# A change to a kernel

A Trainium2 kernel in raw Bass. Each change is traced through the code before it is run; then its result is given, and at the end why.

## The inputs

From the reference program:

~~~python
kernel_name = 'mk_flamingo_gated_d2_seqx_r4_393e32'
~~~

The reference program's inputs, by name, type and shape:

~~~text
x: float32 [2, 512, 256]
ctx_1024: float32 [2, 1024, 256]
mask_BxS2_ff1: float32 [2, 1024]
mask_BxS2_ik0: int32 [2, 1024]
g_xattn: float32 [2]
g_ffn: float32 [2]
L0_xattn_cos: float32 [1024, 32]
L0_xattn_sin: float32 [1024, 32]
L0_xattn_ln_lat_g: float32 [256]
L0_xattn_ln_lat_b: float32 [256]
L0_xattn_ln_ctx_g: float32 [256]
L0_xattn_ln_ctx_b: float32 [256]
L0_xattn_Wq: float32 [256, 1024]
L0_xattn_Wkv: float32 [256, 2048]
L0_xattn_Wo: float32 [1024, 256]
L0_xattn_bo: float32 [256]
L0_ffn_clip_x: float32 [1]
L0_ffn_clip_down: float32 [1]
L0_ffn_w_gate: float32 [704, 256]
L0_ffn_w_up: float32 [704, 256]
L0_ffn_w_down: float32 [256, 704]
L1_xattn_Wq: float32 [256, 256]
L1_xattn_bq: float32 [256]
L1_xattn_Wk: float32 [256, 256]
L1_xattn_bk: float32 [256]
L1_xattn_Wv: float32 [256, 256]
L1_xattn_bv: float32 [256]
L1_xattn_Wo: float32 [256, 256]
L1_xattn_bo: float32 [256]
L1_ffn_kernel: float32 [256, 256]
L1_ffn_bias: float32 [256]
L1_ffn_a: float32 [256, 16]
L1_ffn_b: float32 [16, 256]
~~~

## The kernel

This version passes the check below. Parts that the changes do not touch are left out, as marked.

~~~python
from contextlib import ExitStack
import concourse.bass as bass
from concourse import mybir
F32 = mybir.dt.float32
F32R = mybir.dt.float32r
BF16 = mybir.dt.bfloat16
I32 = mybir.dt.int32
ALU = mybir.AluOpType
ACT = mybir.ActivationFunctionType
AX = mybir.AxisListType
ABSMAX = bass.bass_isa.ReduceOp.absmax
P = 128
D = 256
KC = D // P
NB = 2
S = 512
SK = 1024
QT = S // P
KT = SK // P
NT = NB * QT
# ... lines 21 to 40 left out
def f32(ap):
    return ap.bitcast(F32)
class Steps:
    def __init__(self, engine, semaphore):
        self.engine, self.semaphore, self.count = engine, semaphore, 0
    def step(self, instruction):
        instruction.then_inc(self.semaphore, 1)
        self.count += 1
        return self.count
    def done(self, count=None):
        self.engine.wait_ge(self.semaphore, self.count if count is None else count)
# ... lines 52 to 54 left out
def largest_magnitude(dve, steps, out, least, x):
    steps.step(dve.tensor_reduce(out, x, AX.X, ALU.max))
    steps.link(dve.tensor_reduce(least, x, AX.X, ALU.min))
    steps.link(dve.scalar_tensor_tensor(out=out, in0=least, scalar=-1.0, in1=out, op0=ALU.mult, op1=ALU.max))
def allocate(nc, ctx, tag):
    def sb(name, shape, dt=F32):
        return ctx.enter_context(nc.sbuf_tensor(f"{tag}_{name}", shape, dt))
    def ps(name, shape, dt=F32):
        return ctx.enter_context(nc.psum_tensor(f"{tag}_{name}", shape, dt))
    def sem(name):
        return ctx.enter_context(nc.semaphore(f"{tag}_{name}"))
# ... lines 66 to 80 left out
def prepare(nc, A, K):
    with ExitStack() as ctx:
# ... lines 83 to 116 left out
        s_bias, s_bias_out = sem("bias"), sem("bias_out")
# ... lines 118 to 133 left out
        def _(sp):
            for half in range(2):
                t = slice(half * CT // 2, (half + 1) * CT // 2)
                sp.dma_start(ctx_rows[:, t, :], A["ctx"][half].rearrange("(t p) d -> p t d", p=P)) \
                    .then_inc(s_load["ctx"], 16)
            for b in range(NB):
                sp.dma_start(K["x"][:, b * QT:(b + 1) * QT, :], A["x"][b].rearrange("(t p) d -> p t d", p=P)) \
# ... lines 141 to 144 left out
            sp.wait_ge(s_bias, 1)
            for h in range(4):
                for row, part in enumerate((bias_hi, bias_lo)):
                    sp.dma_start(K["key_bias"][:, row, h, :], f32(part)).then_inc(s_bias_out, 16)
# ... lines 149 to 158 left out
        def _(act):
# ... lines 160 to 179 left out
            for c, (kind, index) in enumerate(chunks):
# ... lines 181 to 191 left out
                else:
                    if kind == "lat" and index == (0, 0):
                        act.wait_ge(s_bias, 1)
# ... lines 195 to 215 left out
        def _(dve):
# ... lines 217 to 242 left out
            dve.tensor_tensor(bias_lo, bias, f32(bias_hi), ALU.subtract).then_inc(s_bias, 1)
# ... lines 244 to 306 left out
def attend_rotary(nc, A, K, W):
    with ExitStack() as ctx:
# ... lines 309 to 313 left out
        keys = [[sb(f"keys{b}{h}", [P, SK], F32R) for h in range(2)] for b in range(2)]
# ... lines 315 to 329 left out
        scores = [ps(f"scores{i}", [P, 2 * S]) for i in range(2)]
# ... lines 331 to 339 left out
        s_scores, s_exp, s_clip = sem("scores"), sem("exp"), sem("clip")
# ... lines 341 to 346 left out
        def each_section(engine, section):
            for b in range(NB):
                section(0, b, True)
            with engine.Fori(1, PAIRS - 1) as pair:
# ... lines 351 to 359 left out
        def _(sp):
# ... lines 361 to 365 left out
            def spread_queries(n, parity):
                sp.wait_ge(s_qs, n + 1)
                for h in range(2):
                    rows = slice(h * DH0, (h + 1) * DH0)
                    for src, dst in ((qs_hi, q_hi), (qs_lo, q_lo)):
                        for half in range(2):
                            sp.dma_start(f32(dst[parity][h][half * DH0:(half + 1) * DH0, :]), f32(src[rows, :])) \
                                .then_inc(s_qdma, 16)
            def spread_keys(n, parity, c):
                pos = slice(c * S, (c + 1) * S)
                sp.wait_ge(s_ks, 2 * n + c + 1)
                for h in range(2):
                    rows = slice(h * DH0, (h + 1) * DH0)
                    for half, src in enumerate((k_hi, k_lo)):
                        sp.dma_start(f32(keys[parity][h][half * DH0:(half + 1) * DH0, pos]), f32(src[rows, pos])) \
# ... lines 381 to 407 left out
        def _(pe):
# ... lines 409 to 430 left out
            def score(n, b, kt):
                u = KT * n + kt
                pe.wait_ge(s_exp, u + 1)
                for h in range(2):
                    k_tile = keys[b][h][:, kt * P:(kt + 1) * P]
                    out = scores[kt % 2][:, h * S:(h + 1) * S]
# ... lines 437 to 482 left out
        def _(act):
# ... lines 484 to 512 left out
            def section(pair, b, more):
                n = 2 * pair + b
                for kt in range(KT):
# ... lines 516 to 522 left out
                    act.activation(probs[kt % 4][:, :], scores[kt % 2][:, :], ACT.Exp, scale=DH0 ** -0.5) \
# ... lines 524 to 554 left out
        def _(dve):
# ... lines 556 to 587 left out
            def invert(n, part):
                dve.wait_ge(s_den, n + 2)
                half = slice(part * S // 2, (part + 1) * S // 2)
                if part == 0:
                    dve.wait_ge(s_norm, n + 1)
                dve.reciprocal(rden[:, half], den[:, half]).then_inc(s_rden, 1)
# ... lines 594 to 644 left out
def load_feed_weights(engine, A, W):
    for i, w in enumerate((A["w_gate"], A["w_up"])):
        engine.dma_start(W["rows"][i][:, 0:FT - 1, :], w[0:(FT - 1) * P, :].rearrange("(t p) d -> p t d", p=P)) \
            .then_inc(W["s_w"][i], 16)
        engine.dma_start(W["rows"][i][0:FLAST, FT - 1, :], w[(FT - 1) * P:FF, :]).then_inc(W["s_w"][i], 16)
# ... lines 650 to 685 left out
        def _(sp):
            sp.dma_start(w[:, :, :], A["wo"].rearrange("(i p) n -> p i n", p=P)).then_inc(s_w, 16)
            for i in range(4):
                at = slice(i * TOK // 4, (i + 1) * TOK // 4)
                sp.dma_start(rows_t[:, :, at], K["attended_t"].rearrange("(i p) t -> p i t", p=P)[:, :, at]) \
                    .then_inc(s_rows[i], 16)
            sp.dma_start(W["rows"][2][:, :, :], A["w_down"].rearrange("(o p) i -> p o i", p=P)) \
                .then_inc(W["s_w"][2], 16)
            sp.dma_start(bo[:, :], A["bo"].partition_broadcast(P)).then_inc(s_bo, 16)
        @block.tensor
        def _(pe):
            pe.wait_ge(s_w, 16)
            for t in range(NT):
                pe.wait_ge(s_rows[t // 2], 16)
                for i in range(INNER // P):
                    mm = pe.matmul(mm_ps[t][:, :], rows_t[:, i, t * P:(t + 1) * P], w[:, i, :],
                                   start=i == 0, stop=i == INNER // P - 1)
                mm.then_inc(s_mm, 1)
        @block.vector
        def _(dve):
            quantise_weights(dve, Steps(dve, s_dve), W)
            dve.wait_ge(s_bo, 16)
            for t in range(NT):
                dve.wait_ge(s_mm, t + 1)
                if t >= 2:
                    dve.wait_ge(s_out, t - 1)
                dve.tensor_tensor(part[:, t % 2, :], mm_ps[t][:, :], bo[:, :], ALU.add).then_inc(s_part, 1)
                dve.wait_ge(s_part, t + 1)
                dve.scalar_tensor_tensor(out=K["x"][:, t, :], in0=part[:, t % 2, :], scalar=K["gates"][:, 0:1],
                                         in1=K["x"][:, t, :], op0=ALU.mult, op1=ALU.add).then_inc(s_out, 1)
MAX_ROWS = 96
SPLIT_PARTS = (("keys_hi", "queries_hi"), ("keys_hi", "queries_lo"), ("keys_lo", "queries_hi"),
               ("keys_lo", "queries_lo"))
MASKED_INITS = 12
MAX_INITS = 2
def masked_tiles(nc, ctx):
    sb, ps, sem = allocate(nc, ctx, "mk")
    M = {"keys": [sb(f"keys{b}", [P, 4, SK], F32R) for b in range(2)],
         "queries": [sb(f"queries{b}", [P, 4, S], F32R) for b in range(2)],
         "max_queries": [sb(f"max_queries{b}", [MAX_ROWS, 4, S], F32R) for b in range(2)],
         "values": [sb(f"values{b}", [P, KT, 4, 2, DH1]) for b in range(2)],
         "s_init": sem("init"), "s_bias": sem("bias"), "s_max_init": sem("max_init"),
         "s_keys": [[sem(f"keys{b}{i}") for i in range(2)] for b in range(2)],
         "s_max_keys": [[sem(f"max_keys{b}{i}") for i in range(2)] for b in range(2)]}
    return M
def masked_constants(pool, M, which):
    parts = []
    for b in range(NB):
        parts += [(M["max_queries"][b][64:MAX_ROWS, :, :], 0.0), (M["keys"][b][64:P, :, :], 0.0),
                  (M["max_queries"][b][64:66, :, :], 1.0), (M["keys"][b][96:98, :, :], 1.0),
                  (M["queries"][b][64:P, :, :], 0.0), (M["queries"][b][64:66, :, :], 1.0)]
    for i in which:
        part, value = parts[i]
        pool.memset(f32(part), value).then_inc(M["s_init"], 1)
        pool.wait_ge(M["s_init"], i + 1)
def head_rows(K, name, quad):
    return K[name].rearrange("(g h d) s -> d g h s", h=4, d=DH1)[:, quad]
def load_keys(engine, K, tile, semaphore, quad, b, i):
    for row, (k, _) in enumerate(SPLIT_PARTS):
        engine.dma_start(f32(tile[row * DH1:(row + 1) * DH1, :, i * S:(i + 1) * S]),
                         head_rows(K, k, quad)[:, :, b * SK + i * S:b * SK + (i + 1) * S]).then_inc(semaphore, 16)
def load_queries(engine, K, tile, semaphore, quad, b):
# ... lines 748 to 759 stand in the diff
        w_int, w_scale = W["int"], W["scale"]
        gate_t = sb("gate_t", [P, KC, FT * P], BF16)
        up_t = sb("up_t", [P, KC, FT * P], BF16)
        down_t = sb("down_t", [P, FT, D], BF16)
        down_scale = sb("down_scale", [P, D])
        diag = sb("diag", [P, KC, P])
        ident_bf = sb("ident_bf", [P, P], BF16)
        x_norm = sb("x_norm", [P, NT, D])
        x_int = sb("x_int", [P, NT, D], BF16)
        x_t = sb("x_t", [P, KC, TOK], BF16)
        silu = sb("silu", [P, 2, S])
        hidden = sb("hidden", [P, FT, TOK])
        h_int = sb("h_int", [P, FT, TOK], BF16)
        magnitude = sb("magnitude", [P, 2, S])
        h_max = sb("h_max", [P, FT * NB])
        stats = sb("stats", [P, NT, 6])
        mv = sb("mv", [P, NT, 2])
        rstd = sb("rstd", [P, NT])
        small = sb("small", [P, 12])
        row_scale = sb("row_scale", [P, 2, FT])
        part = sb("part", [P, 2, D])
        tr = [ps(f"tr{i}", [P, 2 * S], BF16) for i in range(2)]
        gu = [[ps(f"gu{i}{j}", [P, S]) for j in range(2)] for i in range(2)]
        mm_ps = [ps(f"mm{i}", [P, D]) for i in range(2)]
        s_dve, s_var, s_std = sem("dve"), sem("var"), sem("std")
        s_ident, s_xint, s_hint = sem("ident"), sem("xint"), sem("hint")
        s_tr, s_evac, s_diag, s_bcast = sem("tr"), sem("evac"), sem("diag"), sem("bcast")
        s_sig, s_abs, s_hmax = sem("sig"), sem("abs"), sem("hmax")
        s_amax, s_all = sem("amax"), sem("all")
        s_scaled, s_gate, s_up, s_silu, s_hidden = sem("scaled"), sem("gate"), sem("up"), sem("silu"), sem("hidden")
        s_mm, s_part, s_out, s_zero = sem("mm"), sem("part"), sem("out"), sem("zero")
        SIG, XMAX, XSC, XINV, HMAX, HSC, HINV, OSC = range(0, 8)
        w_chunks = [("gate", t) for t in range(0, FT, 2)] + [("up", t) for t in range(0, FT, 2)] \
            + [("down", t) for t in range(0, FT, 2)]
        x_chunks = [("x", (k, b)) for k in range(KC) for b in range(NB)]
        chunks = w_chunks + x_chunks
        def rows_of(t):
            return P if t < FT - 1 else FLAST
# ... lines 798 to 805 stand in the diff
                pool.memset(part, 0.0).then_inc(s_zero, 1)
                pool.wait_ge(s_zero, i + 1)
            for n, dst in enumerate((XMAX, HMAX)):
                masked_constants(pool, M, range(n * MASKED_INITS // 2, (n + 1) * MASKED_INITS // 2))
                pool.wait_ge(s_amax, n + 1)
                pool.partition_all_reduce(small[:, dst:dst + 1], small[:, 8 + n:9 + n], P, ABSMAX).then_inc(s_all, 1)
                pool.wait_ge(s_all, n + 1)
        @block.scalar
        def _(act):
            act.wait_ge(s_var, 1)
            act.activation(rstd[:, :], rstd[:, :], ACT.Sqrt).then_inc(s_std, 1)
            act.activation(small[:, 10:12], K["clips"][:, :], ACT.Sigmoid).then_inc(s_sig, 1)
            for c in range(len(chunks)):
                kind, index = chunks[c]
                act.wait_ge(s_tr, c + 1)
                if kind in ("gate", "up"):
                    dst = (gate_t if kind == "gate" else up_t)[:, :, index * P:(index + 2) * P]
                    src = tr[c % 2][:, 0:4 * P].rearrange("p (k t) -> p k t", k=KC)
                elif kind == "down":
                    dst = down_t[:, index:index + 2, :].rearrange("p t d -> p (t d)")
                    src = tr[c % 2][:, 0:4 * P]
                else:
                    k, b = index
                    dst, src = x_t[:, k, b * S:(b + 1) * S], tr[c % 2][:, 0:S]
                act.activation(dst, src, ACT.Copy).then_inc(s_evac, 1)
            act.wait_ge(s_scaled, 1)
            def magnitude_of(j):
                t, b = j // NB, j % NB
                r = slice(0, rows_of(t))
                act.wait_ge(s_hidden, j + 1)
                if j >= 2:
                    act.wait_ge(s_hmax, j - 1)
                act.activation(magnitude[r, b, :], hidden[r, t, b * S:(b + 1) * S], ACT.Abs).then_inc(s_abs, 1)
            for t in range(FT):
                for b in range(NB):
                    j = NB * t + b
                    r = slice(0, rows_of(t))
                    act.wait_ge(s_gate, j + 1)
                    if j >= 2:
                        act.wait_ge(s_hidden, j - 1)
                    act.activation(silu[r, b, :], gu[b][0][r, :], ACT.Silu, scale=row_scale[r, 0, t:t + 1]) \
                        .then_inc(s_silu, 1)
                    if j >= 1:
                        magnitude_of(j - 1)
            magnitude_of(FT * NB - 1)
        @block.vector
        def _(dve):
            steps = Steps(dve, s_dve)
            def to_integers(x, y, inverse):
                steps.link(dve.tensor_scalar(x, x, inverse, MAGIC, ALU.mult, ALU.add))
                steps.link(dve.tensor_scalar(x, x, MAGIC + 127.0, MAGIC - 128.0, ALU.min, ALU.max))
                steps.link(dve.tensor_scalar(y, x, MAGIC, None, ALU.subtract))
            layer_norm_statistics(dve, None, steps, K["x"], NT, stats, mv, rstd, s_var, s_std)
            dve.tensor_copy(ident_bf[:, :], K["ident"][:, :]).then_inc(s_ident, 1)
            dve.wait_ge(s_zero, 2)
            for o in range(KC):
                dve.tensor_scalar(diag[:, o, :], K["ident"][:, :], w_scale[:, 2, o:o + 1], None, ALU.mult) \
                    .then_inc(s_diag, 1)
            dve.wait_ge(s_std, 1)
            layer_norm_rows(dve, steps, K["x"], x_norm, NT, mv, rstd)
            flat = x_norm[:, :, :].rearrange("p t d -> p (t d)")
            largest_magnitude(dve, steps, small[:, 8:9], small[:, XINV:XINV + 1], flat)
            dve.sem_inc(s_amax, 1)
# ... lines 869 to 880 left out
            def reduce_magnitude(j):
                r = slice(0, rows_of(j // NB))
                dve.wait_ge(s_abs, j + 1)
                dve.tensor_reduce(h_max[r, j:j + 1], magnitude[r, j % NB, :], AX.X, ALU.max).then_inc(s_hmax, 1)
# ... lines 885 to 898 left out
            steps.link(dve.tensor_reduce(small[:, 9:10], h_max[:, :], AX.X, ALU.max))
# ... lines 900 to 917 left out
        def _(pe):
            def turn(c):
# ... lines 920 to 922 left out
                for i in range(4):
# ... lines 924 to 931 left out
                    else:
                        k, b = index
                        src = x_int[:, b * QT + i, k * P:(k + 1) * P]
                        out = tr[c % 2][:, i * P:(i + 1) * P]
                    mm = pe.transpose(out, src, ident_bf[:, :])
                mm.then_inc(s_tr, 1)
            pe.wait_ge(s_ident, 1)
            for c in range(len(w_chunks)):
                turn(c)
            pe.wait_ge(s_diag, 2)
            for o in range(KC):
                mm = pe.matmul(mm_ps[0][:, o * P:(o + 1) * P], K["ones"][:, :], diag[:, o, :], start=True, stop=True)
            mm.then_inc(s_bcast, 1)
            pe.wait_ge(s_xint, 1)
            for c in range(len(w_chunks), len(chunks)):
                turn(c)
            pe.wait_ge(s_evac, len(chunks))
            for t in range(FT):
                for b in range(NB):
                    j = NB * t + b
                    r = slice(0, rows_of(t))
                    if j >= 2:
                        pe.wait_ge(s_silu, j - 1)
                        pe.wait_ge(s_hidden, j - 1)
                    for i, (w, s) in enumerate(((gate_t, s_gate), (up_t, s_up))):
                        for k in range(KC):
                            mm = pe.matmul(gu[b][i][r, :], w[:, k, t * P:t * P + rows_of(t)], x_t[:, k, b * S:(b + 1) * S],
                                           start=k == 0, stop=k == KC - 1)
                        mm.then_inc(s, 1)
            for t in range(NT):
                pe.wait_ge(s_hint, t // QT + 1)
                if t >= 1:
                    pe.wait_ge(s_part, t)
                else:
                    pe.wait_ge(s_part, 1)
                for f in range(FT):
                    n = rows_of(f)
                    mm = pe.matmul(mm_ps[t % 2][:, :], h_int[0:n, f, t * P:(t + 1) * P], down_t[0:n, f, :],
                                   start=f == 0, stop=f == FT - 1)
                mm.then_inc(s_mm, 1)
def query_second(nc, A, K, M):
    with ExitStack() as ctx:
        sb, ps, sem = allocate(nc, ctx, "q2")
        x_norm = sb("x_norm", [P, NT, D])
        x_t = sb("x_t", [P, KC, TOK])
        w_rows = sb("w_rows", [P, KC, D])
        w_t = sb("w_t", [P, KC, D])
        bq = sb("bq", [P, KC])
        stats = sb("stats", [P, NT, 6])
        mv = sb("mv", [P, NT, 2])
        rstd = sb("rstd", [P, NT])
        q = sb("q", [P, 2, S])
        q_hi = sb("q_hi", [P, KC * NB, S], F32R)
        q_lo = sb("q_lo", [P, KC * NB, S], F32R)
        tr = [ps(f"tr{i}", [P, S]) for i in range(4)]
        mm_ps = [ps(f"mm{i}", [P, S]) for i in range(2)]
        s_w, s_dve, s_var, s_std, s_rows = sem("w"), sem("dve"), sem("var"), sem("std"), sem("rows")
        s_tr, s_evac, s_mm, s_q, s_split, s_out = sem("tr"), sem("evac"), sem("mm"), sem("q"), sem("split"), sem("out")
        chunks = [("w", 0)] + [("x", (k, b)) for b in range(NB) for k in range(KC)]
        block = ctx.enter_context(nc.Block())
        @block.gpsimd
        def _(pool):
            for b in range(NB):
                pool.memset(f32(M["max_keys"][b][64:MAX_ROWS, :, :]), 0.0).then_inc(M["s_max_init"], 1)
                pool.wait_ge(M["s_max_init"], b + 1)
        @block.sync
# ... lines 998 to 1005 stand in the diff
                for part, dram in ((q_hi, K["queries_hi"]), (q_lo, K["queries_lo"])):
                    sp.dma_start(dram[o * P:(o + 1) * P, b * S:(b + 1) * S], f32(part[:, j, :])).then_inc(s_out, 16)
            sp.wait_ge(s_out, 32 * KC * NB)
        @block.tensor
        def _(pe):
            for c, (kind, index) in enumerate(chunks):
                if kind == "w":
                    pe.wait_ge(s_w, 32)
                else:
                    pe.wait_ge(s_rows, index[1] + 1)
                if c >= 4:
                    pe.wait_ge(s_evac, c - 3)
                for i in range(4):
                    if kind == "w":
                        src = w_rows[:, i % 2, (i // 2) * P:(i // 2 + 1) * P]
                    else:
                        k, b = index
                        src = x_norm[:, b * QT + i, k * P:(k + 1) * P]
                    mm = pe.transpose(tr[c % 4][:, i * P:(i + 1) * P], src, K["ident"][:, :])
                mm.then_inc(s_tr, 1)
            for j in range(KC * NB):
                b, o = j // KC, j % KC
                pe.wait_ge(s_evac, 1 + KC * (b + 1))
                if j >= 2:
                    pe.wait_ge(s_q, j - 1)
                for k in range(KC):
                    mm = pe.matmul(mm_ps[j % 2][:, :], w_t[:, k, o * P:(o + 1) * P], x_t[:, k, b * S:(b + 1) * S],
                                   start=k == 0, stop=k == KC - 1)
                mm.then_inc(s_mm, 1)
        @block.scalar
        def _(act):
            act.wait_ge(s_var, 1)
            act.activation(rstd[:, :], rstd[:, :], ACT.Sqrt).then_inc(s_std, 1)
            for c, (kind, index) in enumerate(chunks):
                act.wait_ge(s_tr, c + 1)
                if kind == "w":
                    dst = w_t[:, :, :].rearrange("p k o -> p (k o)")
                else:
                    k, b = index
                    dst = x_t[:, k, b * S:(b + 1) * S]
                act.activation(dst, tr[c % 4][:, :], ACT.Copy).then_inc(s_evac, 1)
        @block.vector
        def _(dve):
            steps = Steps(dve, s_dve)
            layer_norm_statistics(dve, None, steps, K["x"], NT, stats, mv, rstd, s_var, s_std)
            dve.wait_ge(s_std, 1)
            layer_norm_rows(dve, steps, K["x"], x_norm, NT, mv, rstd)
            dve.sem_inc(s_rows, NB)
            dve.wait_ge(s_w, 32)
            for j in range(KC * NB):
                o = j % KC
                dve.wait_ge(s_mm, j + 1)
                if j >= 2:
                    dve.wait_ge(s_split, j - 1)
                dve.tensor_scalar(q[:, j % 2, :], mm_ps[j % 2][:, :], bq[:, o:o + 1], DH1 ** -0.5, ALU.add, ALU.mult) \
                    .then_inc(s_q, 1)
                dve.wait_ge(s_q, j + 1)
                steps.link(dve.tensor_copy(q_hi[:, j, :], q[:, j % 2, :]))
                dve.tensor_tensor(q_lo[:, j, :], q[:, j % 2, :], f32(q_hi[:, j, :]), ALU.subtract).then_inc(s_split, 1)
# ... lines 1065 to 1070 stand in the diff
            M[n] for n in ("keys", "queries", "max_queries", "values", "max_keys"))
        probs = [sb(f"probs{i}", [P, 2 * S]) for i in range(4)]
        halves = sb("halves", [P, QT * 4, 2])
        row_max = sb("row_max", [P, QT, 4])
        neg = sb("neg", [P, QT, 2, 4])
        neg_t = sb("neg_t", [8, S])
        out_t = sb("out_t", [P, S])
        rden = sb("rden", [P, QT, 4])
        scores = [ps(f"scores{i}", [P, 2 * S]) for i in range(2)]
        half_ps = [ps(f"half{i}", [P, S]) for i in range(2)]
        acc = ps("acc", [P, S])
        aux = ps("aux", [P, S])
        s_keys, s_max_keys = M["s_keys"], M["s_max_keys"]
        s_max_queries = [sem(f"max_queries{b}") for b in range(2)]
        s_queries = [sem(f"queries{b}") for b in range(2)]
        s_half, s_red, s_max, s_neg_hi, s_neg, s_turn_max, s_neg_t, s_negdma = (
            sem("half"), sem("red"), sem("max"), sem("neg_hi"), sem("neg"), sem("turn_max"), sem("neg_t"),
            sem("negdma"))
        s_scores, s_exp, s_av, s_values = sem("scores"), sem("exp"), sem("av"), sem("values")
        s_out_t, s_turned, s_rden, s_norm = sem("out_t"), sem("turned"), sem("rden"), sem("norm")
        block = ctx.enter_context(nc.Block())
        def each_section(engine, section):
            for b in range(NB):
                section(0, b)
            with engine.Fori(1, QUADS - 1) as quad:
                for b in range(NB):
                    section(quad, b)
            for b in range(NB):
                section(QUADS - 1, b)
        def after(quad, b, ahead):
            return not isinstance(quad, int) or 2 * quad + b + ahead < 2 * QUADS
        def first(quad, b):
# ... lines 1103 to 1109 stand in the diff
        @block.sync
        def _(sp):
            for b in range(NB):
                load_queries(sp, K, max_queries[b], s_max_queries[b], 0, b)
                if b == 0:
                    load_queries(sp, K, queries[0], s_queries[0], 0, 0)
            def section(quad, b):
                n = 2 * quad + b
                sp.wait_ge(s_scores, 16 * n + 1)
                if after(quad, b, 2):
                    load_queries(sp, K, max_queries[b], s_max_queries[b], quad + 1, b)
                    load_keys(sp, K, max_keys[b], s_max_keys[b][0], quad + 1, b, 0)
                if after(quad, b, 1):
                    load_queries(sp, K, queries[1 - b], s_queries[1 - b], quad + b, 1 - b)
                    if not first(quad, b):
                        for i in range(2):
                            load_keys(sp, K, keys[1 - b], s_keys[1 - b][i], quad + b, 1 - b, i)
                if after(quad, b, 2):
                    load_keys(sp, K, max_keys[b], s_max_keys[b][1], quad + 1, b, 1)
            each_section(sp, section)
        @block.tensor
        def _(pe):
            def half_chunk(n, quad, b, j):
                half, h, qt = j // HALF, j // QT % 4, j % QT
                if j == 0:
                    pe.wait_ge(s_max_queries[b], 64 * (quad + 1))
                if j % HALF == 0:
                    pe.wait_ge(s_max_keys[b][half], 64 * (quad + 1))
                pe.wait_ge(s_red, HALVES * n + j + 1)
                pe.matmul(half_ps[j % 2][:, :], max_queries[b][:, h, qt * P:(qt + 1) * P],
                          max_keys[b][:, h, half * S:(half + 1) * S], start=True, stop=True).then_inc(s_half, 1)
            def turn_max(n):
                pe.wait_ge(s_neg, n + 1)
                if not isinstance(n, int) or n > 0:
                    pe.wait_ge(s_norm, n)
                for qt in range(QT):
                    mm = pe.transpose(aux[0:8, qt * P:(qt + 1) * P],
                                      neg[:, qt, :, :].rearrange("p a h -> p (a h)"), K["ident"][:, :])
                mm.then_inc(s_turn_max, 1)
            def score(n, b, kt, hh):
                pe.wait_ge(s_exp, 16 * n + 2 * kt + hh + 1)
                for h in range(2):
                    mm = pe.matmul(scores[hh][:, h * S:(h + 1) * S],
                                   keys[b][:, 2 * hh + h, kt * P:(kt + 1) * P], queries[b][:, 2 * hh + h, :],
                                   start=True, stop=True)
                mm.then_inc(s_scores, 1)
            def attend(n, b, kt):
                pe.wait_ge(s_exp, 16 * n + 2 * kt + 2 + 2)
                if kt == 0:
                    pe.wait_ge(s_values, n + 1)
                    pe.wait_ge(s_out_t, n + 1)
                for h in range(4):
                    mm = pe.matmul(acc[32 * h:32 * h + 32, :],
                                   values[b][:, kt, h, :, :].rearrange("p a d -> p (a d)"),
                                   probs[(2 * kt + h // 2) % 4][:, (h % 2) * S:(h % 2 + 1) * S],
                                   start=kt == 0, stop=kt == KT - 1)
                mm.then_inc(s_av, 1)
            def turn_output(n, last=False):
                pe.wait_ge(s_out_t, n + 2)
                pe.wait_ge(s_norm, n + 1)
                if not last:
                    pe.wait_ge(s_neg_t, n + 2)
                for qt in range(QT):
                    mm = pe.transpose(aux[:, qt * P:(qt + 1) * P], out_t[:, qt * P:(qt + 1) * P], K["ident"][:, :])
# ... lines 1174 to 1185 stand in the diff
                pe.wait_ge(s_negdma, 16 * n + 16)
                for kt in range(KT):
                    maxima = maxima_at(quad, b, kt)
                    def some(count):
                        for _ in range(min(count, len(maxima))):
                            ahead, j = maxima.pop(0)
                            half_chunk(n + ahead, quad + (b + ahead) // 2, (b + ahead) % 2, j)
                    if kt % 4 == 0:
                        pe.wait_ge(s_keys[b][kt // 4], 64 * (quad + 1))
                    share = len(maxima) // 4
                    score(n, b, kt, 0)
                    some(share)
                    score(n, b, kt, 1)
                    some(share)
                    if kt > 0:
                        attend(n, b, kt - 1)
                    elif not first(quad, b):
                        attend(n - 1, 1 - b, KT - 1)
                    some(2 * share)
                    if kt == 1 and not first(quad, b):
                        turn_output(n - 1)
                    if kt == 4 and after(quad, b, 1):
                        turn_max(n + 1)
            each_section(pe, section)
            attend(2 * QUADS - 1, 1, KT - 1)
            turn_output(2 * QUADS - 1, last=True)
        @block.scalar
        def _(act):
            act.sem_inc(s_exp, 2)
            act.sem_inc(s_out_t, 1)
            def place_max(n, b):
                act.wait_ge(s_turn_max, n + 1)
                act.activation(neg_t[:, :], aux[0:8, :], ACT.Copy).then_inc(s_neg_t, 1)
                act.wait_ge(s_neg_t, n + 1)
                act.dma_start(f32(queries[b][MAX_ROWS:MAX_ROWS + 2, :, :]), neg_t[:, :]).then_inc(s_negdma, 16)
            def output_out(n):
                act.wait_ge(s_av, 8 * n + 8 + 2)
                act.wait_ge(s_turned, n + 1)
                act.activation(out_t[:, :], acc[:, :], ACT.Copy).then_inc(s_out_t, 1)
            place_max(0, 0)
            def section(quad, b):
                n = 2 * quad + b
                for kt in range(KT):
                    for hh in range(2):
                        act.wait_ge(s_scores, 16 * n + 2 * kt + hh + 1)
                        act.wait_ge(s_av, 8 * n + kt + 1)
                        act.activation(probs[(2 * kt + hh) % 4][:, :], scores[hh][:, :], ACT.Exp).then_inc(s_exp, 1)
                    if kt == 0 and not first(quad, b):
                        output_out(n - 1)
                    if kt == 4 and after(quad, b, 1):
                        act.wait_ge(s_negdma, 16 * n + 16)
                        place_max(n + 1, 1 - b)
            each_section(act, section)
            output_out(2 * QUADS - 1)
        @block.gpsimd
        def _(pool):
            pool.sem_inc(s_av, 2)
            for b in range(NB):
                pool.memset(values[b][:, :, :, 1, :], 1.0).then_inc(M["s_init"], 1)
                pool.wait_ge(M["s_init"], MASKED_INITS + 1 + b)
            def stage_values(quad, b, last_av):
                pool.wait_ge(s_av, last_av)
                pool.tensor_copy(values[b][:, :, :, 0, :],
                                 K["v1"].rearrange("p t (g h d) -> p g t h d", h=4, d=DH1)[:, quad, b * KT:(b + 1) * KT]) \
                    .then_inc(s_values, 1)
            stage_values(0, 0, 2)
            def section(quad, b):
                if after(quad, b, 1):
                    stage_values(quad + b, 1 - b, 8 * (2 * quad + b) + 2)
            each_section(pool, section)
        @block.vector
        def _(dve):
            dve.sem_inc(s_red, 2)
            dve.sem_inc(s_norm, 1)
            def reduce_half(n, j):
                half, h, qt = j // HALF, j // QT % 4, j % QT
                dve.wait_ge(s_half, HALVES * n + j + 1)
                dve.tensor_reduce(halves[:, qt * 4 + h, half:half + 1], half_ps[j % 2][:, :], AX.X, ALU.max) \
                    .then_inc(s_red, 1)
            def negate_max(n, first_one=False):
                dve.wait_ge(s_red, HALVES * n + HALVES + 2)
                if not first_one:
                    dve.wait_ge(s_turn_max, n)
                dve.tensor_reduce(row_max[:, :, :].rearrange("p t h -> p (t h)"), halves[:, :, :], AX.X, ALU.max) \
                    .then_inc(s_max, 1)
                dve.wait_ge(s_max, n + 1)
                dve.tensor_scalar(neg[:, :, 0, :].bitcast(F32R), row_max[:, :, :], -1.0, None, ALU.mult) \
                    .then_inc(s_neg_hi, 1)
                dve.wait_ge(s_neg_hi, n + 1)
                dve.scalar_tensor_tensor(out=neg[:, :, 1, :].bitcast(F32R), in0=row_max[:, :, :], scalar=-1.0,
                                         in1=neg[:, :, 0, :], op0=ALU.mult, op1=ALU.subtract).then_inc(s_neg, 1)
            def normalise(n, quad, b):
                dve.wait_ge(s_turned, n + 2)
                turned = aux[:, :].rearrange("p (t h c) -> p t h c", t=QT, h=4)
                dve.wait_ge(s_norm, n + 1)
                dve.reciprocal(rden[:, :, :], turned[:, :, :, DH1]).then_inc(s_rden, 1)
                dve.wait_ge(s_rden, n + 1)
                for qt in range(QT):
                    last = dve.tensor_tensor(
# ... lines 1285 to 1293 stand in the diff
                    for ahead, j in maxima_at(quad, b, kt):
                        reduce_half(n + ahead, j)
                    if kt == 2 and not first(quad, b):
                        normalise(n - 1, quad - 1 + b, 1 - b)
                    if kt == 3 and after(quad, b, 1):
                        negate_max(n + 1)
            each_section(dve, section)
            normalise(2 * QUADS - 1, QUADS - 1, 1)
def finish(nc, A, K):
    with ExitStack() as ctx:
        sb, ps, sem = allocate(nc, ctx, "fin")
        w_rows = sb("w_rows", [P, KC, D])
        w_t = sb("w_t", [P, KC, D])
        rows_t = sb("rows_t", [P, KC, TOK])
        bo = sb("bo", [P, D])
        kern = sb("kern", [P, KC, D])
        lora_a = sb("lora_a", [P, KC, RANK])
        lora_b = sb("lora_b", [RANK, D])
        lora_t = sb("lora_t", [RANK, TOK])
        ff_bias = sb("ff_bias", [P, D])
        part = sb("part", [P, 2, D])
        x_norm = sb("x_norm", [P, NT, D])
        x_t = sb("x_t", [P, KC, TOK])
        y = sb("y", [P, NT, D])
        stats = sb("stats", [P, NT, 6])
        mv = sb("mv", [P, NT, 2])
        rstd = sb("rstd", [P, NT])
        small = sb("small", [P, 4])
        tr = [ps(f"tr{i}", [P, S]) for i in range(4)]
        mm_ps = [ps(f"mm{i}", [P, D]) for i in range(2)]
        low = [ps(f"low{i}", [RANK, S]) for i in range(2)]
        s_w, s_kern, s_load, s_dve, s_var, s_std, s_rows = (
            sem("w"), sem("kern"), sem("load"), sem("dve"), sem("var"), sem("std"), sem("rows"))
        s_tr, s_evac, s_mm, s_part, s_out = sem("tr"), sem("evac"), sem("mm"), sem("part"), sem("out")
        s_low, s_low_t, s_amax, s_all, s_wint, s_store = (
            sem("low"), sem("low_t"), sem("amax"), sem("all"), sem("wint"), sem("store"))
        chunks = [("w", (0, 0))] + [("attn", (k, b)) for b in range(NB) for k in range(KC)] \
            + [("x", (k, b)) for b in range(NB) for k in range(KC)]
        block = ctx.enter_context(nc.Block())
        @block.sync
        def _(sp):
            sp.dma_start(w_rows[:, :, :], A["wo1"].rearrange("(o p) i -> p o i", p=P)).then_inc(s_w, 16)
            sp.dma_start(kern[:, :, :], A["kern"].rearrange("(k p) n -> p k n", p=P)).then_inc(s_kern, 16)
            sp.dma_start(bo[:, :], A["bo1"].partition_broadcast(P)).then_inc(s_load, 16)
            sp.dma_start(ff_bias[:, :], A["ff_bias"].partition_broadcast(P)).then_inc(s_load, 16)
            sp.dma_start(lora_a[:, :, :], A["lora_a"].rearrange("(k p) n -> p k n", p=P)).then_inc(s_load, 16)
            sp.dma_start(lora_b[:, :], A["lora_b"]).then_inc(s_load, 16)
            for t in range(NT):
                sp.wait_ge(s_out, NT + t + 1)
                sp.dma_start(A["out"][t // QT, (t % QT) * P:(t % QT + 1) * P, :], y[:, t, :]).then_inc(s_store, 16)
            sp.wait_ge(s_store, 16 * NT)
        @block.gpsimd
        def _(pool):
            pool.wait_ge(s_amax, 1)
            pool.partition_all_reduce(small[:, 1:2], small[:, 0:1], P, ABSMAX).then_inc(s_all, 1)
        @block.tensor
        def _(pe):
            def turn(c):
                kind, (k, b) = chunks[c]
                if c >= 4:
                    pe.wait_ge(s_evac, c - 3)
                for i in range(4):
                    if kind == "w":
                        src = w_rows[:, i % 2, (i // 2) * P:(i // 2 + 1) * P]
                    else:
                        src = (K["attn_rows"] if kind == "attn" else x_norm)[:, b * QT + i, k * P:(k + 1) * P]
# ... lines 1360 to 1364 left out
            for t in range(NT):
                pe.wait_ge(s_evac, 1 + KC * (t // QT + 1))
# ... lines 1367 to 1383 left out
            for t in range(NT):
                pe.wait_ge(s_low_t, t // QT + 1)
# ... lines 1386 to 1443 left out
def gated_cross_attention(nc, A):
    with ExitStack() as ctx:
        K = {}
# ... lines 1447 to 1449 left out
        for name, shape in (("keys_hi", [D, CTOK]), ("keys_lo", [D, CTOK]), ("queries_hi", [D, TOK]),
                            ("queries_lo", [D, TOK]), ("attended_t", [INNER, TOK]), ("key_bias", [NB, 2, 4, SK])):
# ... lines 1452 to 1463 left out
        with ExitStack() as second:
            M = masked_tiles(nc, second)
            feed_quantised(nc, A, K, M, W)
            M["max_keys"] = [second.enter_context(nc.sbuf_tensor(f"mk_max_keys{b}", [MAX_ROWS, 4, SK], F32R))
                             for b in range(2)]
            query_second(nc, A, K, M)
            attend_masked(nc, A, K, M)
# ... lines 1471 to 1495 left out
~~~

## The check

Each version is built for the chip and then run in the instruction-level simulator with its race detector on. The run must end, and the outputs must be finite and agree with the reference within bounds. A version can fail by a data race, a semaphore race, a deadlock, NaN or inf, wrong values, a read of memory that it has not written, or a refusal by the build. The simulator fills memory that was never written with NaN and refuses most reads of bytes that still belong to an earlier tile. The race detector takes semaphore waits and drains, with what follows from them, as order. Queue order serves between TensorE's matmuls and transposes, except in the row-tile case below; on another engine it does not order a compute instruction's write after an earlier compute instruction's read, whatever the distance. It also counts as data races, when nothing orders them, two engines on one PSUM bank and 32-partition quadrant, reads included; two matmuls from different row tiles of one tiling mode into one bank and quadrant; and two Pool instructions in which different Q7 cores both read or both write the same 16 partitions, the cores being counted from each operand's start partition. A wait on an engine's compute instruction covers its earlier compute instructions. Most reads of SBUF or PSUM bytes last written under another tensor's name are refused, padding included.

## Change 1, to the kernel above

~~~diff
--- before.py
+++ after.py
@@ -748,12 +748,13 @@
     for row, (_, q) in enumerate(SPLIT_PARTS):
         engine.dma_start(f32(tile[row * DH1:(row + 1) * DH1, :, :]),
                          head_rows(K, q, quad)[:, :, b * S:(b + 1) * S]).then_inc(semaphore, 16)
-def first_keys(engine, K, M, name):
+def first_keys(engine, K, M, name, constants, count):
     for b in range(NB):
-        tile = M[name][b]
         for i in range(2):
-            load_keys(engine, K, tile, M[f"s_{name}"][b][i], 0, b, i)
-        engine.dma_start(f32(tile[64:66, :, :]), K["key_bias"][b]).then_inc(M["s_bias"], 16)
+            load_keys(engine, K, M[name][b], M[f"s_{name}"][b][i], 0, b, i)
+    engine.wait_ge(constants, count)
+    for b in range(NB):
+        engine.dma_start(f32(M[name][b][64:66, :, :]), K["key_bias"][b]).then_inc(M["s_bias"], 16)
 def feed_quantised(nc, A, K, M, W):
     with ExitStack() as ctx:
         sb, ps, sem = allocate(nc, ctx, "ffq")
@@ -798,8 +799,7 @@
         block = ctx.enter_context(nc.Block())
         @block.sync
         def _(sp):
-            sp.wait_ge(M["s_init"], MASKED_INITS)
-            first_keys(sp, K, M, "keys")
+            first_keys(sp, K, M, "keys", M["s_init"], MASKED_INITS)
         @block.gpsimd
         def _(pool):
             for i, part in enumerate((hidden[FLAST:P, FT - 1, :], h_max[:, :])):
@@ -998,8 +998,7 @@
         def _(sp):
             sp.dma_start(w_rows[:, :, :], A["wq1"].rearrange("(o p) i -> p o i", p=P)).then_inc(s_w, 16)
             sp.dma_start(bq[:, :], A["bq1"].rearrange("(k p) -> p k", p=P), allow_slow_non_contiguous=True).then_inc(s_w, 16)
-            sp.wait_ge(M["s_max_init"], MAX_INITS)
-            first_keys(sp, K, M, "max_keys")
+            first_keys(sp, K, M, "max_keys", M["s_max_init"], MAX_INITS)
             for j in range(KC * NB):
                 b, o = j // KC, j % KC
                 sp.wait_ge(s_split, j + 1)
@@ -1065,6 +1064,7 @@
 def attend_masked(nc, A, K, M):
     HALVES = 2 * QT * 4
     HALF = HALVES // 2
+    AHEAD = 8
     with ExitStack() as ctx:
         sb, ps, sem = allocate(nc, ctx, "msk")
         keys, queries, max_queries, values, max_keys = (
@@ -1103,7 +1103,7 @@
             return isinstance(quad, int) and quad == 0 and b == 0
         def maxima_at(quad, b, kt):
             if first(quad, b) and kt < 4:
-                return [(1, j) for j in range(8 * kt, 8 * kt + 8)]
+                return [(1, j) for j in range(AHEAD + 6 * kt, AHEAD + 6 * kt + 6)]
             if kt < 4:
                 return [(1, j) for j in range(HALF + 4 * kt, HALF + 4 * kt + 4)] if after(quad, b, 1) else []
             return [(2, j) for j in range(4 * kt - 16, 4 * kt - 12)] if after(quad, b, 2) else []
@@ -1174,12 +1174,21 @@
                 mm.then_inc(s_turned, 1)
             pe.sem_inc(s_turned, 1)
             pe.wait_ge(M["s_bias"], 64)
-            for j in range(HALVES):
-                half_chunk(0, 0, 0, j)
-            turn_max(0)
-            for b in range(NB):
-                for i in range(2):
-                    pe.wait_ge(s_keys[b][i], 64)
+            pe.wait_ge(s_max_queries[0], 64)
+            for half in range(2):
+                pe.wait_ge(s_max_keys[0][half], 64)
+            for i in range(HALF):
+                h, qt = i // QT, i % QT
+                if i >= 2:
+                    pe.wait_ge(s_red, 2 * i)
+                for half in range(2):
+                    mm = pe.matmul(scores[i % 2][:, half * S:(half + 1) * S], max_queries[0][:, h, qt * P:(qt + 1) * P],
+                                   max_keys[0][:, h, half * S:(half + 1) * S], start=True, stop=True)
+                mm.then_inc(s_half, 2)
+            for j in range(AHEAD):
+                half_chunk(1, 0, 1, j)
+                if j == 1:
+                    turn_max(0)
             def section(quad, b):
                 n = 2 * quad + b
                 pe.wait_ge(s_queries[b], 64 * (quad + 1))
@@ -1285,9 +1294,14 @@
                         K["attn_rows"][:, b * QT + qt, :].rearrange("p (g h d) -> p g h d", h=4, d=DH1)[:, quad],
                         turned[:, qt, :, 0:DH1], rden[:, qt, :].unsqueeze(2).to_broadcast([P, 4, DH1]), ALU.mult)
                 last.then_inc(s_norm, 1)
-            for j in range(HALVES):
-                reduce_half(0, j)
+            for i in range(HALF):
+                h, qt = i // QT, i % QT
+                dve.wait_ge(s_half, 2 * i + 2)
+                dve.tensor_reduce(halves[:, qt * 4 + h, :], scores[i % 2][:, :].rearrange("p (i s) -> p i s", i=2),
+                                  AX.X, ALU.max).then_inc(s_red, 2)
             negate_max(0, first_one=True)
+            for j in range(AHEAD):
+                reduce_half(1, j)
             def section(quad, b):
                 n = 2 * quad + b
                 for kt in range(KT):
~~~

### Trace

1. The diff, hunk by hunk.
 - `first_keys` gains `constants, count`. Its row loads into partitions 0:64 go first, then the wait, then the `key_bias` loads into 64:66.
 - `feed_quantised`, sync: the wait on `M["s_init"]` for 12 moves inside the helper.
 - `query_second`, sync: the wait on `M["s_max_init"]` for 2 moves likewise.
 - `attend_masked`: `AHEAD = 8` is new.
 - `maxima_at`, first section: runs of eight from `8 * kt` become runs of six from `AHEAD + 6 * kt`.
 - TensorE prologue: section 0's 32 half chunks now go to `scores[i % 2]` in pairs. Eight chunks of n=1 follow on `half_ps`, with `turn_max(0)` after j=1. The four `s_keys` waits are removed.
 - VectorE prologue: 16 reduces of [P, 2, S], then `negate_max(0)`, then eight `reduce_half(1, j)`.

2. Row loads before the constants: does any memset overlap them? `SPLIT_PARTS` has four rows and the bias sits at 64, so DH1 is 16 and the loads cover partitions 0:64. `masked_constants` writes `keys[b][64:P]` and `keys[b][96:98]`, and Pool in `query_second` writes `max_keys[b][64:MAX_ROWS]`. All start at 64 or above, so they are disjoint. The bias DMA into 64:66 does overlap the memsets, and `engine.wait_ge(constants, count)` stands before it with 12 or 2, the number of memsets. In `query_second` the early loads go into newly allocated space at block start, beside the `w_rows` load that also starts without a wait. What the block boundary does is not printed, and nothing here rests on it.

3. The removed `s_keys` waits: is any key read now unguarded? Section code has `pe.wait_ge(s_keys[b][kt // 4], 64 * (quad + 1))` at kt 0 and 4, before each `score` that uses that half. The paired part of the prologue reads keys only from `max_keys[0]`, guarded by `s_max_queries[0]`, both `s_max_keys[0]` semaphores and `s_bias` at 64 (two loads in each of two stages, 16 each); the eight chunks of n=1 read `max_keys[1]`, behind `half_chunk`'s own waits on `s_max_queries[1]` and `s_max_keys[1][0]`. Each load semaphore receives 4 × 16 = 64.

4. Paired prologue on `scores`. Each `scores` tile is [P, 1024] fp32, two banks, and each matmul writes 512 columns, one bank. VectorE starts with `dve.sem_inc(s_red, 2)`, and each reduce adds 2, so after reduce i `s_red` is 2i+4.
 - i=0, 1: no wait, and the tiles are fresh.
 - i=2: waits for 4, which is reduce 0 done, the last reader of `scores[0]`.
 - i=15: waits for 30, which is reduce 13 done, the reader of `scores[1]`.
 `s_half` reaches 2i+2 on the second matmul, and `dve.wait_ge(s_half, 2 * i + 2)` asks exactly that. TensorE matmuls complete in program order, so the first half is covered too. At the end `s_half` = 32 and `s_red` = 34.

5. `then_inc(s_half, 2)` and `then_inc(s_red, 2)` on compute instructions: the Trainium skill's overview gives 1 as the step for compute semaphores, while the code elsewhere raises semaphores by 2 only with `sem_inc`. No printed line shows the builder refusing 2, so this remains a small open risk. The reduce operand [P, 2, S] from PSUM to `halves[:, qt * 4 + h, :]`, [P, 2], has matching shapes and one PSUM input.

6. Does the first `score` overwrite `scores` before the prologue's reduces finish? It waits only for `s_exp` 1, which starts at 2. But `turn_max(0)` has `pe.wait_ge(s_neg, n + 1)`. `s_neg` follows `negate_max(0)`, which waits for `s_red` 32+2 = 34, all sixteen reduces. That is ordered.

7. `halves` is rewritten by `reduce_half(1, 0)` after `negate_max(0)` reads it. `dve.wait_ge(s_max, n + 1)` inside `negate_max` waits for that read's completion, so the write comes after it.

8. Eight chunks of n=1, j = 0..7. `half_chunk` waits for `s_red` 32+j+1.
 - j=0: 33, met at 34.
 - j=1: 34, met. `turn_max(0)` then needs `s_neg` 1, which needs nothing more from TensorE.
 - j=2: 35, met after `reduce_half(1, 0)`, which waits for `s_half` 33, given by j=0.
 - j=7: 40, met after reduce 5.
 After them `s_half` = 40, and `s_red` reaches 42.

9. First section, `maxima_at(0, 0, kt)`: kt=0 gives j 8..13, kt=1 gives 14..19, kt=2 gives 20..25 and kt=3 gives 26..31. The lists cover 8..31 without gaps. Does TensorE issue all of each list? It sets `share = len(maxima) // 4`, then calls `some(share)`, `some(share)` and `some(2 * share)`. With six entries share is 6 // 4 = 1, so the calls take 1 + 1 + 2 = 4. Two entries remain, and the next trip assigns `maxima` anew. The lists of eight gave 2 + 2 + 4 = 8, and lists of four give 1 + 1 + 2 = 4; six is the first length not divisible by four. At kt=0 TensorE issues j = 8, 9, 10, 11 and drops 12 and 13.

10. VectorE's loop is `for ahead, j in maxima_at(quad, b, kt): reduce_half(n + ahead, j)`, with no share, so it expects 8..13. By hand at kt=0:
 - TensorE issues 8..11: `s_half` goes from 40 to 44. Their waits of 41..44 on `s_red` are met by reduces 6..9.
 - VectorE reduces 8..11: `s_red` reaches 34 + 12 = 46.
 - VectorE `reduce_half(1, 12)` waits for `s_half` 32+13 = 45; it stands at 44.
 - TensorE at kt=1 passes `score(0, 0, 1, 0)` (`s_exp` 3, given by ScalarE's first Exp), then calls `half_chunk(1, 0, 1, 14)`, which waits for `s_red` 32+15 = 47; it stands at 46.
 Only `half_chunk` and the prologue raise `s_half`; only `reduce_half`, the prologue reduces and the initial `sem_inc` raise `s_red`. Neither engine can go on.

11. Can another engine break it? ScalarE, Pool and sync raise neither semaphore. ScalarE runs out of `s_scores`, Pool waits for later `s_av`, and sync stalls at its next section's `s_scores` 17. The stall does not depend on timing.

12. Weighing: the prologue's accesses close by steps 4 to 8, and the +2 increment is only an unproven refusal. The certain fault is the integer share: six chunks listed, four issued, with TensorE stuck at 47 on `s_red` and VectorE at 45 on `s_half` from kt=1 of the first section. No race stands ahead of it on the printed lines. The forecast is a deadlock.

Verdict before the run: it deadlocks (chance of passing: 3 in 100).

### Result

The version deadlocked.

~~~text
DeadlockException: Deadlock detected!
simulate(): machine quiescent with 26 timeline(s) still parked — deadlock:
  core 0 I-3703: parked on SemWait { wait: SyncWait { sync_type: semaphore, id: 225, ant_name: Some("msk_scores"), wait_mode: sem_ge_imm, wait_value: Some(17), wait_reg: None }, receive_overhead_ns: 0 }
  core 0 I-3949: parked on SemWait { wait: SyncWait { sync_type: semaphore, id: 218, ant_name: Some("msk_red"), wait_mode: sem_ge_imm, wait_value: Some(47), wait_reg: None }, receive_overhead_ns: 29 }
  core 0 I-5115: parked on SemWait { wait: SyncWait { sync_type: semaphore, id: 225, ant_name: Some("msk_scores"), wait_mode: sem_ge_imm, wait_value: Some(4), wait_reg: None }, receive_overhead_ns: 4 }
  core 0 I-5575: parked on SemWait { wait: SyncWait { sync_type: semaphore, id: 227, ant_name: Some("msk_av"), wait_mode: sem_ge_imm, wait_value: Some(10), wait_reg: None }, receive_overhead_ns: 35 }
  core 0 I-5684: parked on SemWait { wait: SyncWait { sync_type: semaphore, id: 217, ant_name: Some("msk_half"), wait_mode: sem_ge_imm, wait_value: Some(45), wait_reg: None }, receive_overhead_ns: 7 }
[cut]
~~~

## Trying a fix

Steps 9 and 10 found this fault. The `msk_red` line parked at 47 is TensorE before chunk 14, and the `msk_half` line parked at 45 is VectorE before chunk 12. The `msk_scores` 17 line is the sync engine of step 11. The message is cut.

~~~diff
--- before.py
+++ after.py
@@ -1211,5 +1211,5 @@
                     elif not first(quad, b):
                         attend(n - 1, 1 - b, KT - 1)
-                    some(2 * share)
+                    some(len(maxima))
                     if kt == 1 and not first(quad, b):
                         turn_output(n - 1)
~~~

The last call now issues whatever remains: 1 + 1 + 4 for six entries, and 1 + 1 + 2 for four as before. TensorE and VectorE then both handle 8..31, so `s_half` reaches 64 and `s_red` 66, which `negate_max(1)` needs. No tile or semaphore is added. The run already passed the prologue with its increments of 2. Later sections keep their chunk order, so only a race or a wrong value hidden behind the deadlock remains as a risk, and it is small. Chance of passing: 92 in 100.

The patched version passed the check.

The run confirms that issuing the remainder ends the deadlock, and the outputs agree with the reference; it was not run on a chip. The patch cures the fault: TensorE now issues every entry that VectorE reduces. It adds no wait and keeps the paired prologue, `AHEAD` and the early row loads, so no part of the change is given up. The printed lines show no second place that splits a list this way.

## Why change 1 failed

The rule is that, where each side of a semaphore hand-off waits for a count that the other raises once per entry of the same list, both sides must handle the same entries. `some(share)`, `some(share)` and `some(2 * share)` issue four times `len(maxima) // 4`, while VectorE walks the whole list. Before the change the lists held eight, four or no entries, all of which `// 4` divides, so nothing was lost.

A chip would hang too, since nothing can satisfy these waits: an unsatisfiable set of waits in the Trainium skill's page on debugging hangs; not run there.

The trace in hindsight. The forecast was right. Step 9 decided it, and the counts of step 10 hold.

Step 5 left open whether `then_inc(s_half, 2)` would be refused: the run was built and reached waits beyond the prologue, so the builder and simulator took it; the chip was not run. The patched version keeps that line and passes.

Step 2's "nothing here rests on it" holds for the forecast only: if the space of `max_keys` was used by the block before, the order of its early loads does rest on the unprinted block boundary, as that of the `w_rows` load does. The same holds for the early loads into `keys` in `feed_quantised`, which no longer wait for `M["s_init"]`.

To carry over. When a change alters the length of a work list that one engine splits with integer division and another engine walks whole, count the entries each side handles for every length the list can take.
